# A change to a kernel

A Trainium2 kernel in Tile for eight cores. Each change is traced through the code before it is run; then its result is given, and at the end why.

## The inputs

From the reference program:

~~~python
kernel_name = 'mk_audio_tower_d1_tok_audfeat1024_r4_a91889'
~~~

The reference program's inputs, by name, type and shape, before any split over the cores:

~~~text
x: bfloat16 [64, 125, 256]
L0_tok_h0: bfloat16 [8]
L0_attn_Wq: bfloat16 [256, 256]
L0_attn_bq: bfloat16 [256]
L0_attn_Wk: bfloat16 [256, 256]
L0_attn_bk: bfloat16 [256]
L0_attn_Wv: bfloat16 [256, 256]
L0_attn_bv: bfloat16 [256]
L0_attn_Wo: bfloat16 [256, 256]
L0_attn_bo: bfloat16 [256]
L0_ffn_w_router: bfloat16 [256, 8]
L0_ffn_w1: bfloat16 [8, 256, 1024]
L0_ffn_b1: bfloat16 [8, 1024]
L0_ffn_w2: bfloat16 [8, 1024, 256]
L0_ffn_b2: bfloat16 [8, 256]
~~~

## The kernel

This version passes the check below.

~~~python
import numpy as np
import ml_dtypes
import concourse.bass as bass
import concourse.tile as tile
from concourse import mybir
from concourse.kernels.custom_comms.mesh import tile_mesh_allgather_device
from concourse.libnrt import PhysicalAddress, get_dma_mask_from_physical, logical_to_physical_core_id
BF = mybir.dt.bfloat16
F32 = mybir.dt.float32
U32 = mybir.dt.uint32
ACT = mybir.ActivationFunctionType
ALU = mybir.AluOpType
AX = mybir.AxisListType
GROUPS = [list(range(8))]
NB = 8
T = 125
S1 = 66
S = 36
NT = NB * S
C = 96
NC3 = 3
D = 256
H = 16
E = 8
HID = 1024
CAP = 768
SL = 104
NEG = -3.0e38
def input_shard_spec():
    return {"x": (("core_a", "core_b", "hbm"), None, None)}
def _consts():
    bf = ml_dtypes.bfloat16
    parts = {}
    off = 0
    def put(name, arr):
        nonlocal off
        a = np.zeros((128, arr.shape[1]), np.float32)
        a[: arr.shape[0]] = arr
        parts[name] = (off, arr.shape[1], a)
        off += arr.shape[1]
    put("ident", np.eye(128))
    idg = np.tile(np.concatenate([np.eye(C), np.zeros((C, 1))], 1), (1, NC3 * E)).astype(bf)
    put("lt", (np.arange(C)[:, None] < np.arange(C)[None, :]).astype(np.float32))
    put("iota1", np.tile(np.arange(1, 129)[None, :], (128, 1)))
    eo = np.zeros((128, 64))
    eo[:, 0:16] = 1
    eo[:, 48:64] = 1
    put("eo", eo)
    slopes = np.array([1.0 / ((2.0**8) ** (1.0 / H)) ** (k + 1) for k in range(H)], np.float32)
    hi = slopes.astype(bf).astype(np.float32)
    lo = (slopes - hi).astype(bf).astype(np.float32)
    sl = np.zeros((12, C))
    kp = np.zeros((12, 2, 4, 3, S))
    for c in range(3):
        for hf in range(2):
            r = 2 * (c * 2 + hf)
            heads = hf * 8 + (C * c + np.arange(C)) // S
            sl[r] = hi[heads]
            sl[r + 1] = lo[heads]
            kp[r : r + 2, hf, :, c, :] = np.arange(S)
    kb = np.concatenate([sl, kp.reshape(12, -1)], axis=1).astype(bf)
    cb = np.concatenate([p[2] for p in parts.values()], axis=1).astype(bf)
    offs = {k: (v[0], v[1]) for k, v in parts.items()}
    cf = np.zeros((128, 12), np.float32)
    p = np.arange(128)
    for h in range(8):
        cf[:, h] = 0.25 * (p // 16 == h)
    cf[:, 8] = 1e-5
    pm = np.zeros((8, 8, C), np.float32)
    for q in range(8):
        pm[q, :q, :] = 1.0
    cm = np.zeros((S1, 2 * (S1 + T) + T + S), np.float32)
    rr, ll = np.arange(32) // 8, np.arange(32) % 8
    rsel = (np.arange(S1)[None, :] % 4 == rr[:, None]).astype(np.float32)
    tsel = ((np.arange(T)[None, :] + 6 - 2 * rr[:, None]) % 8 == ll[:, None]).astype(np.float32)
    cm[0:32, 0:S1] = rsel
    cm[0:32, S1 : S1 + T] = tsel
    d = np.arange(T)[None, :] - 2 * np.arange(S1)[:, None] + 6
    band = ((d >= 0) & (d < 8)).astype(np.float32)
    cm[:, S1 + T : S1 + T + T] = band
    cm[:, S1 + T + T : S1 + T + T + S] = band[0:S, 0:S1].T
    return cb, offs, cf, pm, cm.astype(bf), kb, idg
def kernel(tc, ins, outs):
    nc = tc.nc
    cb_np, co, cf_np, pm_np, cm_np, kb_np, idg_np = _consts()
    cb_d = nc.inline_tensor(cb_np, name="cb_const")
    cf_d = nc.inline_tensor(cf_np, name="cf_const")
    pm_d = nc.inline_tensor(pm_np, name="pm_const")
    kb_d = nc.inline_tensor(kb_np, name="kb_const")
    idg_d = nc.inline_tensor(idg_np, name="idg_const")
    cm_d = nc.inline_tensor(cm_np, name="cm_const")
    out_flat = outs[0].rearrange("b s d -> (b s) d")
    import contextlib
    with contextlib.ExitStack() as es:
        cp = es.enter_context(tc.sbuf_pool(name="const", bufs=1))
        wk = es.enter_context(tc.sbuf_pool(name="work", bufs=1))
        rot = es.enter_context(tc.sbuf_pool(name="rot", bufs=3))
        accp = es.enter_context(tc.psum_pool(name="acc", bufs=1))
        psw = es.enter_context(tc.psum_pool(name="psw", bufs=2))
        pss = es.enter_context(tc.psum_pool(name="pss", bufs=4))
        def wps(shape, dt=F32):
            return psw.tile(shape, dt, name="w", tag="w")
        def sps(shape, dt=F32):
            return pss.tile(shape, dt, name="s", tag="s")
        h0c = cp.tile([32, 1], BF, name="h0c")
        h0 = ins["L0_tok_h0"]
        nc.scalar.dma_start(out=h0c[:], in_=h0[:].unsqueeze(0).to_broadcast([4, 8]).unsqueeze(2))
        cm = cp.tile([S1, cm_np.shape[1]], BF, name="cm")
        nc.sync.dma_start(out=cm[:], in_=cm_d[:, :])
        x_sb = cp.tile([T, NB, D], BF, name="x_sb")
        xr = ins["x"].rearrange("b t d -> t b d")
        nc.sync.dma_start(out=x_sb[:, 0:4, :], in_=xr[:, 0:4, :])
        nc.scalar.dma_start(out=x_sb[:, 4:8, :], in_=xr[:, 4:8, :])
        nc.scalar.preload_act_table_set("natural_log_exp_and_others")
        cb = cp.tile([128, cb_np.shape[1]], BF, name="cb")
        nc.sync.dma_start(out=cb[:], in_=cb_d[:, :])
        rows = cp.tile([72, 128], BF, name="rows")
        cf = cp.tile([128, 12], F32, name="cf")
        nc.gpsimd.dma_start(out=cf[:], in_=cf_d[:, :])
        for k, nm in enumerate(["bq", "bk", "bv", "bo"]):
            nc.gpsimd.dma_start(
                out=rows[64 + 2 * k : 66 + 2 * k, :],
                in_=ins["L0_attn_" + nm].rearrange("(c p) -> c p", p=128),
            )
        def K(name):
            o, n = co[name]
            return cb[:, o : o + n]
        ident = K("ident")
        def load_w(name, eng):
            t = cp.tile([128, 2, D], BF, name=name)
            eng.dma_start(out=t[:], in_=ins[name].rearrange("(k p) n -> p k n", p=128))
            return t
        kb = cp.tile([12, kb_np.shape[1]], BF, name="kb")
        nc.gpsimd.dma_start(out=kb[:], in_=kb_d[:, :])
        wq = load_w("L0_attn_Wq", nc.sync)
        wk_ = load_w("L0_attn_Wk", nc.sync)
        nc.sync.dma_start(out=rows[0:64, :], in_=ins["L0_ffn_b1"].rearrange("e (c p) -> (e c) p", p=128))
        wv = load_w("L0_attn_Wv", nc.sync)
        wo = load_w("L0_attn_Wo", nc.sync)
        wr = cp.tile([128, 2, E], BF, name="wr")
        nc.gpsimd.dma_start(out=wr[:], in_=ins["L0_ffn_w_router"].rearrange("(k p) e -> p k e", p=128))
        bo = cp.tile([1, D], BF, name="bo")
        nc.sync.dma_start(out=bo[:], in_=ins["L0_attn_bo"][:].unsqueeze(0))
        b2 = cp.tile([E, D], BF, name="b2")
        nc.sync.dma_start(out=b2[:], in_=ins["L0_ffn_b2"][:, :])
        idg_t = cp.tile([C, NC3, E, C + 1], BF, name="idg")
        nc.sync.dma_start(out=idg_t[:].rearrange("p c e n -> p (c e n)"), in_=idg_d[:, :])
        pid = nc.sync.partition_id()
        pm = cp.tile([8, C], F32, name="pm")
        nc.sync.dma_start(out=pm[:], in_=pm_d[bass.ds(pid, 1), :, :].rearrange("o r c -> (o r) c"))
        w1 = []
        w2 = []
        for e in range(E):
            a = cp.tile([128, 2, HID], BF, name=f"w1_{e}")
            nc.sync.dma_start(out=a[:], in_=ins["L0_ffn_w1"][e].rearrange("(k p) n -> p k n", p=128))
            b = cp.tile([128, 8, D], BF, name=f"w2_{e}")
            nc.sync.dma_start(out=b[:], in_=ins["L0_ffn_w2"][e].rearrange("(k p) n -> p k n", p=128))
            w1.append(a)
            w2.append(b)
        ones = cp.tile([128, 128], BF, name="ones")
        nc.vector.memset(ones[:], 1.0)
        wide = cp.tile([128, 512], BF, name="wide")
        nc.vector.memset(wide[:], 0.0)
        mpad = cp.tile([T, C + S + C], BF, name="mpad")
        nc.vector.memset(mpad[:], 0.0)
        onesd = cp.tile([128, 128], BF, name="onesd")
        nc.vector.memset(onesd[:], 1.0 / D)
        p_sb = cp.tile([C, NB, 3, 2, 64], BF, name="p_sb")
        nc.gpsimd.memset(p_sb[:, :, :, 0, S:64], 0.0)
        v_sb = cp.tile([128, 2, NB, 128], BF, name="v_sb")
        for par in range(2):
            vz = v_sb[:, par, :, :].rearrange("p b (j w) -> p (b j) w", w=32)
            nc.gpsimd.memset(vz[:, :, 16 - 16 * par : 32 - 16 * par], 0.0)
        lg = cp.tile([C, NC3, 16], F32, name="lg")
        nc.gpsimd.memset(lg[:], NEG)
        top2 = cp.tile([C, NC3, 8], F32, name="top2")
        nc.gpsimd.memset(top2[:], NEG)
        hand = contextlib.ExitStack()
        hand.enter_context(tc.manual_schedule(engines={mybir.EngineType.PE, mybir.EngineType.DVE, mybir.EngineType.Activation}))
        def warm(n):
            t = wps([128, 512])
            for _ in range(n):
                nc.tensor.matmul(t[:], ones[:], wide[:], start=True, stop=True, skip_group_check=True)
        warm(6)
        lh = wk.tile([32, S1 + S1], BF, name="lh")
        h0f = wk.tile([32, 1], F32, name="h0f")
        nc.vector.tensor_copy(h0f[:], h0c[:])
        nc.vector.tensor_scalar(lh[:], cm[0:32, 0 : 2 * S1], h0f[:, 0:1], None, ALU.mult)
        nm0 = wk.tile([T, 4], F32, name="nm0")
        nm1 = wk.tile([T, 4], F32, name="nm1")
        nmb = wk.tile([T, NB], BF, name="nmb")
        a_ps = wps([S1, T + S])
        nc.tensor.matmul(a_ps[:, 0:T], lh[:, 0:S1], cm[0:32, S1 : S1 + T], start=True, stop=True, skip_group_check=True)
        nc.tensor.matmul(a_ps[:, T : T + S], lh[:, S1 : 2 * S1], cm[0:32, 0:S], start=False, stop=True, skip_group_check=True)
        a12 = wk.tile([S1, T + S], BF, name="a12")
        nc.vector.tensor_tensor(a12[:], a_ps[:], cm[:, S1 + T : S1 + T + T + S], ALU.mult)
        warm(2)
        mt_ps = wps([T, S])
        nc.tensor.matmul(mt_ps[:], a12[:, 0:T], a12[:, T : T + S], start=True, stop=True)
        nc.vector.tensor_reduce(nm0[:, 0:2], x_sb[:, 0:2, :], axis=AX.X, op=ALU.add)
        nc.vector.tensor_copy(mpad[:, C : C + S], mt_ps[:])
        mt = mpad[:, C : C + S]
        nc.vector.tensor_reduce(nm0[:, 2:4], x_sb[:, 2:4, :], axis=AX.X, op=ALU.add)
        nc.vector.tensor_scalar(nmb[:, 0:4], nm0[:], -1.0 / D, None, ALU.mult)
        for b in range(4, 8):
            junk = rot.tile([T, D], BF, name="junk")
            nc.scalar.activation(junk[:], x_sb[:, b, :], ACT.Copy, scale=-1.0 / D, accum_out=nm1[:, b - 4 : b - 3])
        nc.vector.tensor_copy(nmb[:, 4:8], nm1[:])
        warm(2)
        accA = accp.tile([C, 2, D], F32, name="accA")
        accB = accp.tile([C, 2, D], F32, name="accB")
        def acc(c):
            return accA[:, c, :] if c < 2 else accB[:, 0, :]
        def lgp(c):
            return accB[:, 1, E * c : E * c + E]
        def residual(c):
            first = c != 1
            for b in range(NB):
                o = S * b - C * c
                if o <= -S or o >= C:
                    continue
                nc.tensor.matmul(acc(c), mpad[:, C - o : 2 * C - o], x_sb[:, b, :], start=first, stop=False, skip_group_check=True)
                first = False
        def keep_busy(n):
            for _ in range(n):
                nc.tensor.matmul(accB[:, 1, 32:D], ones[:, 0:C], wide[:, 0 : D - 32], start=False, stop=False, skip_group_check=True)
        HN = NT // 2
        xT = wk.tile([128, 2, NT], BF, name="xT")
        hTb = wk.tile([128, 2, NT], BF, name="hTb")
        hT = [sps([128, 2, 4, S]) for _ in range(2)]
        var_ps = [sps([128, HN]) for _ in range(2)]
        sqs = [rot.tile([128, 2, HN], BF, name="sq") for _ in range(2)]
        def tokens(g):
            for bb in range(4):
                for k in range(2):
                    nc.tensor.matmul(
                        hT[g][:, k, bb, :], x_sb[:, 4 * g + bb, 128 * k : 128 * k + 128], mt,
                        start=(bb + k == 0), stop=False, skip_group_check=True,
                    )
        def centre(g):
            for bb in range(4):
                b = 4 * g + bb
                for k in range(2):
                    nc.tensor.matmul(hT[g][:, k, bb, :], nmb[:, b : b + 1].to_broadcast([T, 128]), mt, start=False, stop=True, skip_group_check=True)
            nc.scalar.activation(sqs[g][:].rearrange("p k s -> p (k s)"), hT[g][:].rearrange("p k b s -> p (k b s)"), ACT.Square)
        def variance(g):
            for k in range(2):
                nc.tensor.matmul(var_ps[g][:], onesd[:], sqs[g][:, k, :], start=(k == 0), stop=(k == 1))
        lnv = [rot.tile([128, HN], F32, name="lnv") for _ in range(2)]
        rstd = [rot.tile([128, HN], F32, name="rstd") for _ in range(2)]
        def normalise(g):
            nc.scalar.activation(rstd[g][:], lnv[g][:], ACT.Exp, scale=-0.5)
            nc.vector.tensor_tensor(
                xT[:, :, HN * g : HN * g + HN],
                hT[g][:].rearrange("p k b s -> p k (b s)"),
                rstd[g][:].unsqueeze(1).to_broadcast([128, 2, HN]),
                ALU.mult,
            )
        tokens(0)
        tokens(1)
        centre(0)
        centre(1)
        variance(0)
        residual(2)
        nc.scalar.activation(lnv[0][:], var_ps[0][:], ACT.Ln, bias=cf[:, 8:9])
        variance(1)
        residual(0)
        residual(1)
        bias_ps = wps([128, 72], BF)
        nc.tensor.transpose(bias_ps[:], rows[:], ident[0:72, 0:72])
        bias = cp.tile([128, 72], F32, name="bias")
        nc.vector.tensor_copy(bias[:], bias_ps[:])
        bvo = cp.tile([128, 4], BF, name="bvo")
        nc.vector.tensor_copy(bvo[:], bias[:, 68:72])
        normalise(0)
        nc.scalar.activation(lnv[1][:], var_ps[1][:], ACT.Ln, bias=cf[:, 8:9])
        normalise(1)
        for g in range(2):
            nc.scalar.activation(hTb[:, :, HN * g : HN * g + HN], hT[g][:].rearrange("p k b s -> p k (b s)"), ACT.Copy)
        wrm = wps([128, 2, E])
        for k in range(2):
            nc.tensor.matmul(wrm[:, 0, :], onesd[:], wr[:, k, :], start=(k == 0), stop=(k == 1))
        wrc = cp.tile([128, 2, E], F32, name="wrc")
        nc.vector.tensor_tensor(wrc[:], wr[:], wrm[:, 0:1, :].to_broadcast([128, 2, E]), ALU.subtract)
        wrs = cp.tile([128, 2, 2, E], BF, name="wrs")
        nc.vector.tensor_copy(wrs[:, 0, :, :], wrc[:])
        nc.vector.tensor_tensor(wrs[:, 1, :, :], wrc[:], wrs[:, 0, :, :], ALU.subtract)
        wot_ps = wps([128, 2, 2, 128], BF)
        for i in range(2):
            for j in range(2):
                nc.tensor.transpose(wot_ps[:, j, i, :], wo[:, i, 128 * j : 128 * j + 128], ident)
        wot = cp.tile([128, 2, D], BF, name="wot")
        nc.scalar.activation(wot[:], wot_ps[:].rearrange("p j i n -> p j (i n)"), ACT.Copy)
        s_ps = []
        def open_scores(i):
            hf = i % 2
            s_ = sps([C, 4, 3, S])
            s_ps.append(s_)
            nc.tensor.matmul(
                s_[:].rearrange("p b c k -> p (b c k)"), kb[:, 0:C], kb[:, C + 432 * hf : C + 432 * hf + 432],
                start=True, stop=False, skip_group_check=True,
            )
        qT = wk.tile([128, 2, NT], BF, name="qT")
        kT = wk.tile([128, 2, NT], BF, name="kT")
        qbd = wk.tile([128, 2, NB, 8, S], BF, name="qbd")
        def project(w, hf):
            p_ = wps([128, NT])
            for k in range(2):
                nc.tensor.matmul(p_[:], w[:, k, 128 * hf : 128 * hf + 128], xT[:, k, :], start=(k == 0), stop=(k == 1))
            return p_
        def spread(h, eng):
            o = qbd[:, :, :, h, :]
            i = qT[:].rearrange("p f (b s) -> p f b s", b=NB)
            if eng is nc.scalar:
                nc.scalar.activation(o, i, ACT.Copy, scale=cf[:, h : h + 1])
            else:
                eng.tensor_scalar(o, i, cf[:, h : h + 1], None, ALU.mult)
        def scores(i):
            g, hf = i // 2, i % 2
            for bb in range(4):
                b = 4 * g + bb
                q2 = qbd[:, hf, b, :, :].rearrange("p h s -> p (h s)")
                for c in range(3):
                    nc.tensor.matmul(
                        s_ps[i][:, bb, c, :], q2[:, C * c : C * c + C], kT[:, hf, S * b : S * b + S],
                        start=False, stop=False, skip_group_check=True,
                    )
            nm = rot.tile([C, 12], BF, name="nmax")
            s3 = s_ps[i][:].rearrange("p b c k -> p (b c) k")
            nc.vector.tensor_reduce(nm[:], s3, axis=AX.X, op=ALU.max, negate=True)
            return nm
        def expo(i, nm):
            g, hf = i // 2, i % 2
            s3 = s_ps[i][:].rearrange("p b c k -> p (b c) k")
            nc.tensor.matmul(s3, ident[0:C, 0:C], nm[:].unsqueeze(2).to_broadcast([C, 12, S]), start=False, stop=True, skip_group_check=True)
            nc.scalar.activation(
                p_sb[:, 4 * g : 4 * g + 4, :, hf, 0:S].rearrange("p b c k -> p (b c) k"), s3, ACT.Exp
            )
        v_ps = []
        def values(g):
            v_ = wps([128, 4, 128])
            v_ps.append(v_)
            for bb in range(4):
                b = 4 * g + bb
                for k in range(2):
                    for hf in range(2):
                        nc.tensor.matmul(
                            v_[64 * hf : 64 * hf + S, bb, :],
                            xT[:, k, S * b : S * b + S],
                            wv[:, k, 128 * hf : 128 * hf + 128],
                            start=(k == 0), stop=(k == 1), skip_group_check=True,
                        )
        def keep_values(g, hf, par, eng):
            r = slice(64 * hf, 64 * hf + S)
            o = v_sb[r, par, 4 * g : 4 * g + 4, :].rearrange("p b (j w) -> p b j w", w=32)[:, :, :, 16 * par : 16 * par + 16]
            i = v_ps[g][r, :, :].rearrange("p b (j w) -> p b j w", w=32)[:, :, :, 16 * par : 16 * par + 16]
            if eng is nc.scalar:
                nc.scalar.activation(o, i, ACT.Copy)
            else:
                nc.vector.tensor_copy(o, i)
        pt_sb = wk.tile([128, NB, 288], BF, name="pt_sb")
        pt_ps = {}
        def turn_p(i):
            pt_ps[i] = sps([128, 2, 288], BF)
            for bb in range(2):
                for c in range(3):
                    src = p_sb[:, 2 * i + bb, c, :, :].rearrange("p h k -> p (h k)")[:, 0 : 64 + S]
                    nc.tensor.transpose(pt_ps[i][0 : 64 + S, bb, C * c : C * c + C], src, ident[0:C, 0:C])
        def keep_p(i, eng):
            o = pt_sb[0 : 64 + S, 2 * i : 2 * i + 2, :]
            if eng is nc.scalar:
                nc.scalar.activation(o, pt_ps[i][0 : 64 + S, :, :], ACT.Copy)
            else:
                nc.vector.tensor_copy(o, pt_ps[i][0 : 64 + S, :, :])
        oeo, _ = co["eo"]
        ctx = wk.tile([128, 2, NB, S], BF, name="ctx")
        xds = {}
        def context(g):
            tiles = xds[g] = []
            for hf in range(2):
                xd = (wps if g == 0 else sps)([128, 2, 4, S])
                tiles.append(xd)
                r = slice(64 * hf, 64 * hf + S)
                for j in range(4):
                    for par in range(2):
                        h = 2 * j + par
                        nc.tensor.matmul(
                            xd[32 * j : 32 * j + 32, 0, :, :],
                            cb[r, oeo + 32 * par : oeo + 32 * par + 32],
                            pt_sb[r, 4 * g : 4 * g + 4, S * h : S * h + S],
                            start=(par == 0), stop=(par == 1), skip_group_check=True,
                        )
            for hf in range(2):
                xd = tiles[hf]
                r = slice(64 * hf, 64 * hf + S)
                for bb in range(4):
                    b = 4 * g + bb
                    for j in range(4):
                        for par in range(2):
                            h = 2 * j + par
                            nc.tensor.matmul(
                                xd[32 * j : 32 * j + 32, 1, bb, :],
                                v_sb[r, par, b, 32 * j : 32 * j + 32],
                                pt_sb[r, b, S * h : S * h + S],
                                start=(par == 0), stop=(par == 1), skip_group_check=True,
                            )
        def keep_context(g):
            for hf in range(2):
                xd = xds[g][hf]
                lden = rot.tile([128, 4, S], F32, name="lden")
                nc.scalar.activation(lden[:], xd[:, 0, :, :], ACT.Ln)
                rden = rot.tile([128, 4, S], F32, name="rden")
                nc.scalar.activation(rden[:], lden[:], ACT.Exp, scale=-1.0)
                nc.vector.tensor_tensor(ctx[:, hf, 4 * g : 4 * g + 4, :], xd[:, 1, :, :], rden[:], ALU.mult)
        p_ = project(wq, 0)
        nc.scalar.activation(qT[:, 0, :], p_[:], ACT.Identity, bias=bias[:, 64:65])
        p_ = project(wq, 1)
        nc.vector.tensor_scalar(qT[:, 1, :], p_[:], bias[:, 65:66], None, ALU.add)
        for h in range(6):
            spread(h, nc.vector)
        spread(7, nc.gpsimd)
        for hf in range(2):
            p_ = project(wk_, hf)
            nc.scalar.activation(kT[:, hf, :], p_[:], ACT.Identity, bias=bias[:, 66 + hf : 67 + hf])
            if hf == 0:
                spread(6, nc.scalar)
        for i in range(4):
            open_scores(i)
        values(0)
        values(1)
        for g in range(2):
            for hf in range(2):
                for par in range(2):
                    if g + hf + par < 3:
                        keep_values(g, hf, par, nc.scalar)
        wow_ps = wps([128, 2, E])
        for i in range(2):
            for j in range(2):
                for v in range(2):
                    nc.tensor.matmul(wow_ps[:, i, :], wot[:, j, 128 * i : 128 * i + 128], wrs[:, v, j, :], start=(j == 0 and v == 0), stop=(j == 1 and v == 1), skip_group_check=True)
        wow = cp.tile([128, 2, E], BF, name="wow")
        nc.vector.tensor_copy(wow[:], wow_ps[:])
        lb_ps = wps([C, E])
        n = 0
        for k in range(2):
            for l, r in ((0, wow[:, k, :]), (2, wrs[:, 0, k, :]), (2, wrs[:, 1, k, :])):
                nc.tensor.matmul(lb_ps[:], bvo[:, l + k : l + k + 1].to_broadcast([128, C]), r, start=(n == 0), stop=(n == 5))
                n += 1
        lb = cp.tile([C, E], F32, name="lb")
        nc.vector.tensor_copy(lb[:], lb_ps[:])
        for c in range(NC3):
            for k in range(2):
                nc.tensor.matmul(lgp(c), hTb[:, k, C * c : C * c + C], wr[:, k, :], start=False, stop=False, skip_group_check=True)
        def output_bias(c):
            nc.tensor.matmul(acc(c), ones[0:1, 0:C], bo[:], start=False, stop=False, skip_group_check=True)
            for k in range(2):
                nc.tensor.matmul(acc(c), bvo[:, k : k + 1].to_broadcast([128, C]), wo[:, k, :], start=False, stop=False, skip_group_check=True)
        n0 = scores(0)
        n1 = scores(1)
        n2 = scores(2)
        expo(0, n0)
        n3 = scores(3)
        expo(1, n1)
        keep_values(1, 1, 1, nc.vector)
        output_bias(0)
        expo(2, n2)
        turn_p(0)
        turn_p(1)
        keep_p(0, nc.vector)
        expo(3, n3)
        keep_p(1, nc.vector)
        output_bias(1)
        context(0)
        turn_p(2)
        turn_p(3)
        keep_p(2, nc.vector)
        keep_p(3, nc.vector)
        output_bias(2)
        context(1)
        ctxf = ctx[:].rearrange("p h b s -> p h (b s)")
        xn = wk.tile([C, NC3, D], BF, name="xn")
        nmr = wk.tile([C, NC3], F32, name="nmr")
        stats = wk.tile([C, NC3, 6], F32, name="stats")
        mv = wk.tile([C, NC3, 2], F32, name="mv")
        ln2 = wk.tile([C, NC3], F32, name="ln2")
        rs2 = wk.tile([C, NC3], F32, name="rs2")
        mx = wk.tile([C, NC3, 8], F32, name="mx")
        rep = wk.tile([C, NC3, 16], F32, name="rep")
        selb = wk.tile([C, NC3, E], BF, name="selb")
        q1 = wk.tile([C, NC3, E], F32, name="q1")
        q1b = wk.tile([C, NC3, E], BF, name="q1b")
        olt, _ = co["lt"]
        lt = cb[0:C, olt : olt + C]
        oio, _ = co["iota1"]
        iota1 = cb[0:C, oio : oio + SL]
        pk = wk.tile([C, NC3, E, SL], BF, name="pk")
        def out_proj(c):
            for k in range(2):
                nc.tensor.matmul(acc(c), ctxf[:, k, C * c : C * c + C], wo[:, k, :], start=False, stop=(k == 1), skip_group_check=True)
        def route():
            nc.vector.tensor_tensor(
                lg[:, :, 0:E], accB[:, 1, 0 : NC3 * E].rearrange("p (c e) -> p c e", c=NC3),
                lb[:].unsqueeze(1).to_broadcast([C, NC3, E]), ALU.add,
            )
            for c in range(NC3):
                nc.vector.max(mx[:, c, :], lg[:, c, 0:E])
            stat(2)
            nc.vector.tensor_copy(top2[:, :, 0:2], mx[:, :, 0:2])
            for c in range(NC3):
                nc.vector.match_replace(rep[:, c, :], top2[:, c, :], lg[:, c, :], 3.0e38)
            nc.vector.tensor_scalar(selb[:], rep[:, :, 0:E], 1.0e38, None, ALU.is_gt)
            stat(1)
        def logits_attn(c):
            for k in range(2):
                nc.tensor.matmul(lgp(c), ctxf[:, k, C * c : C * c + C], wow[:, k, :], start=False, stop=False, skip_group_check=True)
        def stat(c):
            nc.vector.bn_stats(stats[:, c, :], acc(c))
            nc.vector.bn_aggr(mv[:, c, :], stats[:, c, :])
        def scale2(lo, hi):
            nc.scalar.activation(ln2[:, lo:hi], mv[:, lo:hi, 1], ACT.Ln, bias=cf[0:C, 8:9])
            nc.scalar.activation(rs2[:, lo:hi], ln2[:, lo:hi], ACT.Exp, scale=-0.5)
        def norm2(lo, hi):
            nc.vector.scalar_tensor_tensor(nmr[:, lo:hi], mv[:, lo:hi, 0], -1.0, rs2[:, lo:hi], ALU.mult, ALU.mult)
            for c in range(lo, hi):
                nc.scalar.activation(xn[:, c, :], acc(c), ACT.Identity, bias=nmr[:, c : c + 1], scale=rs2[:, c : c + 1])
        def place():
            pos = wps([C, NC3, E])
            n = 0
            for c in range(NC3):
                for m in range(c + 1):
                    nc.tensor.matmul(pos[:, c, :], lt if m == c else ones[0:C, 0:C], selb[:, m, :], start=(n == 0), stop=(n == 5), skip_group_check=True)
                    n += 1
            nc.vector.scalar_tensor_tensor(q1[:], pos[:], 1.0, selb[:], ALU.add, ALU.mult)
        def one_hot(dst, q, c, eng, lo, hi):
            if eng is nc.gpsimd:
                for e in range(lo, hi):
                    eng.tensor_scalar(dst[:, c, e, :], iota1, q[:, c, e : e + 1], None, ALU.is_equal)
                return
            eng.tensor_tensor(
                dst[:, c, lo:hi, :],
                iota1.unsqueeze(1).to_broadcast([C, hi - lo, SL]),
                q[:, c, lo:hi].unsqueeze(2).to_broadcast([C, hi - lo, SL]),
                ALU.is_equal,
            )
        keep_context(0)
        out_proj(0)
        stat(0)
        keep_context(1)
        scale2(0, 1)
        for c in range(NC3):
            logits_attn(c)
        out_proj(2)
        out_proj(1)
        idle = sps([128, 512])
        def rest_busy(n):
            for _ in range(n):
                nc.tensor.matmul(idle[:], ones[:], wide[:], start=True, stop=True, skip_group_check=True)
        rest_busy(4)
        route()
        scale2(1, 3)
        place()
        cnt_ps = wps([1, E])
        for c in range(NC3):
            nc.tensor.matmul(cnt_ps[:], ones[0:C, 0:1], selb[:, c, :], start=(c == 0), stop=(c == 2))
        rest_busy(3)
        cnt = wk.tile([1, E], F32, name="cnt")
        nc.vector.tensor_copy(cnt[:], cnt_ps[:])
        norm2(0, 1)
        norm2(1, 3)
        for c in range(NC3):
            one_hot(pk, q1, c, nc.vector, 0, 2)
        for c in range(NC3):
            one_hot(pk, q1, c, nc.gpsimd, 6, 8)
        for c in range(NC3):
            one_hot(pk, q1, c, nc.vector, 2, 5)
        cmx = wk.tile([1, 1], mybir.dt.int32, name="cmx")
        nc.vector.tensor_reduce(cmx[:], cnt[:], axis=AX.X, op=ALU.max)
        cnts = wk.tile([8, E], F32, name="cnts")
        tile_mesh_allgather_device(tc, cnts[:], cnt[:], "R p f -> S (R p) f", replica_groups=GROUPS)
        idg = idg_t[:]
        gkb = idg[:, :, :, C]
        gate = wk.tile([C, NC3, E], F32, name="gate")
        def gates():
            ex = wk.tile([C, NC3, E], F32, name="ex")
            nmx = wk.tile([C, NC3], F32, name="nmx")
            nc.vector.scalar_tensor_tensor(nmx[:], mx[:, :, 0], -1.0, rs2[:], ALU.mult, ALU.mult)
            for c in range(NC3):
                nc.scalar.activation(ex[:, c, :], lg[:, c, 0:E], ACT.Exp, bias=nmx[:, c : c + 1], scale=rs2[:, c : c + 1])
            nc.vector.tensor_tensor(ex[:], ex[:], selb[:], ALU.mult)
            gs = wk.tile([C, NC3], F32, name="gs")
            nc.vector.tensor_reduce(gs[:], ex[:], axis=AX.X, op=ALU.add)
            nc.vector.reciprocal(gs[:], gs[:])
            nc.vector.tensor_tensor(gate[:], ex[:], gs[:].unsqueeze(2).to_broadcast([C, NC3, E]), ALU.mult)
        def capacity():
            pre_ps = wps([C, E])
            nc.tensor.matmul(pre_ps[:], pm[:], cnts[:], start=True, stop=True)
            gpos = wk.tile([C, NC3, E], F32, name="gpos")
            nc.vector.tensor_tensor(gpos[:], q1[:], pre_ps[:].unsqueeze(1).to_broadcast([C, NC3, E]), ALU.add)
            nc.vector.scalar_tensor_tensor(gkb, gpos[:], float(CAP) + 0.5, gate[:], ALU.is_lt, ALU.mult)
        def gate_bias():
            gT_ps = wps([E, NT], BF)
            for c in range(NC3):
                nc.tensor.transpose(gT_ps[:, C * c : C * c + C], gkb[:, c, :], ident[0:C, 0:C])
            gT = wk.tile([E, NT], BF, name="gT")
            nc.vector.tensor_copy(gT[:], gT_ps[:])
            for c in range(NC3):
                nc.tensor.matmul(acc(c), gT[:, C * c : C * c + C], b2[:], start=False, stop=False, skip_group_check=True)
        def expert_pass(pk, experts, groups, last=None):
            n = len(experts)
            xgs = []
            st = {}
            def gather(lo, hi):
                xg = rot.tile([128, 2, hi - lo, SL], BF, name="xg")
                for e in range(lo, hi):
                    xgs.append(xg[:, :, e - lo, :])
                for k in range(2):
                    xg_ps = sps([128, (hi - lo) * SL])
                    for c in range(NC3):
                        nc.tensor.matmul(
                            xg_ps[:], xn[:, c, 128 * k : 128 * k + 128], pk[:, c, lo:hi, :].rearrange("p e s -> p (e s)"),
                            start=(c == 0), stop=(c == 2),
                        )
                    dst = xg[:, k, :, :].rearrange("p e s -> p (e s)")
                    if k == 0:
                        nc.scalar.activation(dst, xg_ps[:], ACT.Copy)
                    else:
                        nc.vector.tensor_copy(dst, xg_ps[:])
            def up(e):
                hid = rot.tile([128, 8, SL], BF, name="hid")
                for half in range(2):
                    h_ps = sps([128, 4, SL])
                    for cc in range(4):
                        ch = 4 * half + cc
                        for k in range(2):
                            nc.tensor.matmul(
                                h_ps[:, cc, :], experts[e][0][:, k, 128 * ch : 128 * ch + 128], xgs[e][:, k, :],
                                start=(k == 0), stop=(k == 1),
                            )
                    for cc in range(4):
                        ch = 4 * half + cc
                        bcol = experts[e][2][:, ch : ch + 1]
                        if cc % 2 == 0:
                            nc.scalar.activation(hid[:, ch, :], h_ps[:, cc, :], ACT.Relu, bias=bcol)
                        else:
                            nc.vector.tensor_scalar(hid[:, ch, :], h_ps[:, cc, :], bcol, 0.0, ALU.add, ALU.max)
                st[e] = [hid]
            def turn(e):
                pt_ps = wps([SL, NC3, C + 1])
                for c in range(NC3):
                    nc.tensor.matmul(pt_ps[:, c, :], pk[:, c, e, :], experts[e][3][:, c, :], start=True, stop=True, skip_group_check=True)
                pkT = rot.tile([SL, NC3, C], BF, name="pkT")
                nc.vector.tensor_copy(pkT[:], pt_ps[:, :, 0:C])
                gcol = rot.tile([SL, 1], F32, name="gcol")
                nc.vector.tensor_reduce(gcol[:], pt_ps[:, :, C], axis=AX.X, op=ALU.add)
                st[e] += [pkT, gcol]
            def down(e):
                hid, _, gcol = st[e]
                o_ps = wps([SL, D])
                for ch in range(8):
                    nc.tensor.matmul(o_ps[:], hid[:, ch, :], experts[e][1][:, ch, :], start=(ch == 0), stop=(ch == 7), skip_group_check=True)
                o_sb = rot.tile([SL, D], BF, name="o_sb")
                nc.scalar.activation(o_sb[:], o_ps[:], ACT.Copy, scale=gcol[:, 0:1])
                st[e].append(o_sb)
            def combine(e):
                _, pkT, _, o_sb = st[e]
                for c in range(NC3):
                    nc.tensor.matmul(acc(c), pkT[:, c, :], o_sb[:], start=False, stop=False, skip_group_check=True)
            gather(*groups[0])
            up(0)
            if n > 1:
                gather(*groups[1])
                gates()
                up(1)
                capacity()
            turn(0)
            for e in range(1, n + 1):
                down(e - 1)
                if e < n:
                    turn(e)
                if e == 1:
                    if n > 1:
                        gate_bias()
                if e == 1 and n > 1:
                    for c in range(NC3):
                        one_hot(pk, q1, c, nc.vector, 5, 6)
                if e == 2 and n > 2:
                    gather(*groups[2])
                if e + 1 < n:
                    up(e + 1)
                if e == n and last is not None:
                    last()
                combine(e - 1)
        def overflow():
            over = nc.values_load(cmx[0:1, 0:1], min_val=0, max_val=NT)
            with tc.If(over > SL):
                gko = wk.tile([C, NC3, E], BF, name="gko")
                nc.vector.tensor_copy(gko[:], gkb)
                with tc.For_i(0, E, 1) as ie:
                    w1o = wk.tile([128, 2, HID], BF, name="w1o")
                    nc.sync.dma_start(out=w1o[:], in_=ins["L0_ffn_w1"][bass.ds(ie, 1), :, :].rearrange("o (k p) n -> p (o k) n", p=128))
                    w2o = wk.tile([128, 8, D], BF, name="w2o")
                    nc.sync.dma_start(out=w2o[:], in_=ins["L0_ffn_w2"][bass.ds(ie, 1), :, :].rearrange("o (k p) n -> p (o k) n", p=128))
                    qo = wk.tile([C, NC3, 1], F32, name="qo")
                    nc.vector.tensor_copy(qo[:], q1[:, :, bass.ds(ie, 1)])
                    nc.vector.tensor_copy(gkb[:, :, 0:1], gko[:, :, bass.ds(ie, 1)])
                    bo_ = wk.tile([128, 8], F32, name="bo_")
                    nc.vector.tensor_copy(bo_[:], bias[:, bass.ds(ie * 8, 8)])
                    pko = wk.tile([C, NC3, 1, SL], BF, name="pko")
                    for _ in range(2):
                        nc.vector.tensor_scalar(qo[:], qo[:], -float(SL), None, ALU.add)
                        for c in range(NC3):
                            one_hot(pko, qo, c, nc.vector, 0, 1)
                        expert_pass(pko, [(w1o, w2o, bo_, idg[:, :, 0, :])], [(0, 1)])
        every_expert = [(w1[e], w2[e], bias[:, 8 * e : 8 * e + 8], idg[:, :, e, :]) for e in range(E)]
        expert_pass(pk, every_expert, [(0, 2), (2, 5), (5, 8)], overflow)
        y = wk.tile([C, NC3, D], BF, name="y")
        every = wk.tile([C, NC3, 8, D], BF, name="every")
        out_c = out_flat.rearrange("(r c p) d -> c p r d", r=8, c=NC3)
        def route_to_zero(arm):
            rank = arm.logical % 8
            phys = [logical_to_physical_core_id(arm.logical - rank + r, arm.node_id_4 & 1, trn_type="TRN2") for r in range(8)]
            masks = [get_dma_mask_from_physical(phys[r], phys[0]) for r in range(8)]
            return rank, PhysicalAddress.from_phys(phys[0], node_id=arm.node_id_4), masks
        for c in range(NC3):
            if c == 1:
                nc.vector.tensor_copy(y[:, c, :], acc(c))
            else:
                nc.scalar.activation(y[:, c, :], acc(c), ACT.Copy)
        hand.close()
        with tc.collective(replica_groups=GROUPS, shared_outs=[every[:]], sems=NC3) as cc:
            for arm in tc.SwitchCoreId([mybir.EngineType.Pool, mybir.EngineType.SP], n=256):
                rank, pa, masks = route_to_zero(arm)
                if rank:
                    for c in range(NC3):
                        cc.remote_dma(
                            every[:, c, rank, :], y[:, c, :], remote_sem=cc.sems[c],
                            pid=pa.pnc, routing_id=pa.rid, dma_engine_mask=masks[rank],
                        )
                else:
                    cc.wait_entry_barrier(synchronizes=[every[:]])
                    nc.sync.dma_start(out=out_flat[0:NT, :].rearrange("(c p) d -> p c d", p=C), in_=y[:])
                    total = sum(bin(m).count("1") for m in masks[1:])
                    for c in range(NC3):
                        cc.wait_inc(cc.sems[c], total, acquire=[every[:, c, 1:8, :]])
                        nc.sync.dma_start(out=out_c[c][:, 1:8, :], in_=every[:, c, 1:8, :])
~~~

## The check

Each version is built for the chip and then run in the instruction-level simulator with its race detector on. The run must end, and the outputs must be finite and agree with the reference within bounds. A version can fail by a data race, a semaphore race, a deadlock, NaN or inf, wrong values, a read of memory that it has not written, or a refusal by the build. The simulator fills memory that was never written with NaN and refuses most reads of bytes that still belong to an earlier tile. Tile gives a tile its slot at its first write; tiles of one tag take their slots in the order in which the code first writes them, while other ready work may be reordered; a deadlock over slots is found when the kernel is built. The race detector takes semaphore waits and drains, with what follows from them, as order. Queue order serves between TensorE's matmuls and transposes, except in the row-tile case below; on another engine it does not order a compute instruction's write after an earlier compute instruction's read, whatever the distance. It also counts as data races, when nothing orders them, two engines on one PSUM bank and 32-partition quadrant, reads included; two matmuls from different row tiles of one tiling mode into one bank and quadrant; and two Pool instructions in which different Q7 cores both read or both write the same 16 partitions, the cores being counted from each operand's start partition. A wait on an engine's compute instruction covers its earlier compute instructions. Most reads of SBUF or PSUM bytes last written under another tensor's name are refused, padding included.

## Change 1, to the kernel above

~~~diff
--- before.py
+++ after.py
@@ -210,20 +210,17 @@
         accA = accp.tile([C, 2, D], F32, name="accA")
         accB = accp.tile([C, 2, D], F32, name="accB")
         def acc(c):
-            return accA[:, c, :] if c < 2 else accB[:, 0, :]
+            return accA[:, c - 1, :] if c else accB[:, 0, :]
         def lgp(c):
             return accB[:, 1, E * c : E * c + E]
         def residual(c):
-            first = c != 1
+            first = c != 2
             for b in range(NB):
                 o = S * b - C * c
                 if o <= -S or o >= C:
                     continue
                 nc.tensor.matmul(acc(c), mpad[:, C - o : 2 * C - o], x_sb[:, b, :], start=first, stop=False, skip_group_check=True)
                 first = False
-        def keep_busy(n):
-            for _ in range(n):
-                nc.tensor.matmul(accB[:, 1, 32:D], ones[:, 0:C], wide[:, 0 : D - 32], start=False, stop=False, skip_group_check=True)
         HN = NT // 2
         xT = wk.tile([128, 2, NT], BF, name="xT")
         hTb = wk.tile([128, 2, NT], BF, name="hTb")
@@ -260,44 +257,29 @@
         tokens(1)
         centre(0)
         centre(1)
+        warm(1)
         variance(0)
-        residual(2)
+        residual(0)
         nc.scalar.activation(lnv[0][:], var_ps[0][:], ACT.Ln, bias=cf[:, 8:9])
         variance(1)
-        residual(0)
         residual(1)
+        residual(2)
         bias_ps = wps([128, 72], BF)
         nc.tensor.transpose(bias_ps[:], rows[:], ident[0:72, 0:72])
+        normalise(0)
+        nc.scalar.activation(lnv[1][:], var_ps[1][:], ACT.Ln, bias=cf[:, 8:9])
+        normalise(1)
         bias = cp.tile([128, 72], F32, name="bias")
         nc.vector.tensor_copy(bias[:], bias_ps[:])
         bvo = cp.tile([128, 4], BF, name="bvo")
         nc.vector.tensor_copy(bvo[:], bias[:, 68:72])
-        normalise(0)
-        nc.scalar.activation(lnv[1][:], var_ps[1][:], ACT.Ln, bias=cf[:, 8:9])
-        normalise(1)
+        warm(2)
         for g in range(2):
             nc.scalar.activation(hTb[:, :, HN * g : HN * g + HN], hT[g][:].rearrange("p k b s -> p k (b s)"), ACT.Copy)
-        wrm = wps([128, 2, E])
-        for k in range(2):
-            nc.tensor.matmul(wrm[:, 0, :], onesd[:], wr[:, k, :], start=(k == 0), stop=(k == 1))
-        wrc = cp.tile([128, 2, E], F32, name="wrc")
-        nc.vector.tensor_tensor(wrc[:], wr[:], wrm[:, 0:1, :].to_broadcast([128, 2, E]), ALU.subtract)
-        wrs = cp.tile([128, 2, 2, E], BF, name="wrs")
-        nc.vector.tensor_copy(wrs[:, 0, :, :], wrc[:])
-        nc.vector.tensor_tensor(wrs[:, 1, :, :], wrc[:], wrs[:, 0, :, :], ALU.subtract)
-        wot_ps = wps([128, 2, 2, 128], BF)
-        for i in range(2):
-            for j in range(2):
-                nc.tensor.transpose(wot_ps[:, j, i, :], wo[:, i, 128 * j : 128 * j + 128], ident)
-        wot = cp.tile([128, 2, D], BF, name="wot")
-        nc.scalar.activation(wot[:], wot_ps[:].rearrange("p j i n -> p j (i n)"), ACT.Copy)
         s_ps = []
         def open_scores(i):
-            hf = i % 2
-            s_ = sps([C, 4, 3, S])
-            s_ps.append(s_)
             nc.tensor.matmul(
-                s_[:].rearrange("p b c k -> p (b c k)"), kb[:, 0:C], kb[:, C + 432 * hf : C + 432 * hf + 432],
+                s_ps[i][:].rearrange("p b c k -> p (b c k)"), kb[:, 0:C], kb[:, C + 432 * (i % 2) : C + 432 * (i % 2) + 432],
                 start=True, stop=False, skip_group_check=True,
             )
         qT = wk.tile([128, 2, NT], BF, name="qT")
@@ -412,6 +394,10 @@
                 rden = rot.tile([128, 4, S], F32, name="rden")
                 nc.scalar.activation(rden[:], lden[:], ACT.Exp, scale=-1.0)
                 nc.vector.tensor_tensor(ctx[:, hf, 4 * g : 4 * g + 4, :], xd[:, 1, :, :], rden[:], ALU.mult)
+        for i in range(4):
+            s_ps.append(sps([C, 4, 3, S]))
+        open_scores(2)
+        open_scores(3)
         p_ = project(wq, 0)
         nc.scalar.activation(qT[:, 0, :], p_[:], ACT.Identity, bias=bias[:, 64:65])
         p_ = project(wq, 1)
@@ -419,20 +405,53 @@
         for h in range(6):
             spread(h, nc.vector)
         spread(7, nc.gpsimd)
+        open_scores(0)
         for hf in range(2):
             p_ = project(wk_, hf)
             nc.scalar.activation(kT[:, hf, :], p_[:], ACT.Identity, bias=bias[:, 66 + hf : 67 + hf])
             if hf == 0:
                 spread(6, nc.scalar)
-        for i in range(4):
-            open_scores(i)
+        open_scores(1)
+        def output_bias(c):
+            nc.tensor.matmul(acc(c), ones[0:1, 0:C], bo[:], start=False, stop=False, skip_group_check=True)
+            for k in range(2):
+                nc.tensor.matmul(acc(c), bvo[:, k : k + 1].to_broadcast([128, C]), wo[:, k, :], start=False, stop=False, skip_group_check=True)
         values(0)
+        output_bias(0)
+        output_bias(1)
+        for hf in range(2):
+            for par in range(2):
+                keep_values(0, hf, par, nc.scalar)
+        n0 = scores(0)
+        n1 = scores(1)
+        n2 = scores(2)
+        expo(0, n0)
+        n3 = scores(3)
+        expo(1, n1)
         values(1)
-        for g in range(2):
-            for hf in range(2):
-                for par in range(2):
-                    if g + hf + par < 3:
-                        keep_values(g, hf, par, nc.scalar)
+        for hf in range(2):
+            for par in range(2):
+                keep_values(1, hf, par, nc.scalar if hf else nc.vector)
+        expo(2, n2)
+        turn_p(0)
+        turn_p(1)
+        keep_p(0, nc.vector)
+        expo(3, n3)
+        keep_p(1, nc.vector)
+        wrm = wps([128, 2, E])
+        for k in range(2):
+            nc.tensor.matmul(wrm[:, 0, :], onesd[:], wr[:, k, :], start=(k == 0), stop=(k == 1))
+        wrc = cp.tile([128, 2, E], F32, name="wrc")
+        nc.vector.tensor_tensor(wrc[:], wr[:], wrm[:, 0:1, :].to_broadcast([128, 2, E]), ALU.subtract)
+        wrs = cp.tile([128, 2, 2, E], BF, name="wrs")
+        nc.vector.tensor_copy(wrs[:, 0, :, :], wrc[:])
+        nc.vector.tensor_tensor(wrs[:, 1, :, :], wrc[:], wrs[:, 0, :, :], ALU.subtract)
+        wot_ps = wps([128, 2, 2, 128], BF)
+        for i in range(2):
+            for j in range(2):
+                nc.tensor.transpose(wot_ps[:, j, i, :], wo[:, i, 128 * j : 128 * j + 128], ident)
+        wot = cp.tile([128, 2, D], BF, name="wot")
+        nc.scalar.activation(wot[:], wot_ps[:].rearrange("p j i n -> p j (i n)"), ACT.Copy)
         wow_ps = wps([128, 2, E])
         for i in range(2):
             for j in range(2):
@@ -440,6 +459,11 @@
                     nc.tensor.matmul(wow_ps[:, i, :], wot[:, j, 128 * i : 128 * i + 128], wrs[:, v, j, :], start=(j == 0 and v == 0), stop=(j == 1 and v == 1), skip_group_check=True)
         wow = cp.tile([128, 2, E], BF, name="wow")
         nc.vector.tensor_copy(wow[:], wow_ps[:])
+        context(0)
+        turn_p(2)
+        turn_p(3)
+        keep_p(2, nc.vector)
+        keep_p(3, nc.vector)
         lb_ps = wps([C, E])
         n = 0
         for k in range(2):
@@ -451,30 +475,6 @@
         for c in range(NC3):
             for k in range(2):
                 nc.tensor.matmul(lgp(c), hTb[:, k, C * c : C * c + C], wr[:, k, :], start=False, stop=False, skip_group_check=True)
-        def output_bias(c):
-            nc.tensor.matmul(acc(c), ones[0:1, 0:C], bo[:], start=False, stop=False, skip_group_check=True)
-            for k in range(2):
-                nc.tensor.matmul(acc(c), bvo[:, k : k + 1].to_broadcast([128, C]), wo[:, k, :], start=False, stop=False, skip_group_check=True)
-        n0 = scores(0)
-        n1 = scores(1)
-        n2 = scores(2)
-        expo(0, n0)
-        n3 = scores(3)
-        expo(1, n1)
-        keep_values(1, 1, 1, nc.vector)
-        output_bias(0)
-        expo(2, n2)
-        turn_p(0)
-        turn_p(1)
-        keep_p(0, nc.vector)
-        expo(3, n3)
-        keep_p(1, nc.vector)
-        output_bias(1)
-        context(0)
-        turn_p(2)
-        turn_p(3)
-        keep_p(2, nc.vector)
-        keep_p(3, nc.vector)
         output_bias(2)
         context(1)
         ctxf = ctx[:].rearrange("p h b s -> p h (b s)")
@@ -504,12 +504,12 @@
             )
             for c in range(NC3):
                 nc.vector.max(mx[:, c, :], lg[:, c, 0:E])
-            stat(2)
+            stat(1)
             nc.vector.tensor_copy(top2[:, :, 0:2], mx[:, :, 0:2])
             for c in range(NC3):
                 nc.vector.match_replace(rep[:, c, :], top2[:, c, :], lg[:, c, :], 3.0e38)
             nc.vector.tensor_scalar(selb[:], rep[:, :, 0:E], 1.0e38, None, ALU.is_gt)
-            stat(1)
+            stat(2)
         def logits_attn(c):
             for k in range(2):
                 nc.tensor.matmul(lgp(c), ctxf[:, k, C * c : C * c + C], wow[:, k, :], start=False, stop=False, skip_group_check=True)
@@ -547,10 +547,11 @@
         stat(0)
         keep_context(1)
         scale2(0, 1)
+        norm2(0, 1)
         for c in range(NC3):
             logits_attn(c)
+        out_proj(1)
         out_proj(2)
-        out_proj(1)
         idle = sps([128, 512])
         def rest_busy(n):
             for _ in range(n):
@@ -565,14 +566,11 @@
         rest_busy(3)
         cnt = wk.tile([1, E], F32, name="cnt")
         nc.vector.tensor_copy(cnt[:], cnt_ps[:])
-        norm2(0, 1)
         norm2(1, 3)
         for c in range(NC3):
             one_hot(pk, q1, c, nc.vector, 0, 2)
         for c in range(NC3):
-            one_hot(pk, q1, c, nc.gpsimd, 6, 8)
-        for c in range(NC3):
-            one_hot(pk, q1, c, nc.vector, 2, 5)
+            one_hot(pk, q1, c, nc.gpsimd, 4, 8)
         cmx = wk.tile([1, 1], mybir.dt.int32, name="cmx")
         nc.vector.tensor_reduce(cmx[:], cnt[:], axis=AX.X, op=ALU.max)
         cnts = wk.tile([8, E], F32, name="cnts")
@@ -666,11 +664,14 @@
                 for c in range(NC3):
                     nc.tensor.matmul(acc(c), pkT[:, c, :], o_sb[:], start=False, stop=False, skip_group_check=True)
             gather(*groups[0])
+            if n > 1:
+                for c in range(NC3):
+                    one_hot(pk, q1, c, nc.vector, 2, 4)
             up(0)
             if n > 1:
-                gather(*groups[1])
                 gates()
                 up(1)
+                gather(*groups[1])
                 capacity()
             turn(0)
             for e in range(1, n + 1):
@@ -680,9 +681,6 @@
                 if e == 1:
                     if n > 1:
                         gate_bias()
-                if e == 1 and n > 1:
-                    for c in range(NC3):
-                        one_hot(pk, q1, c, nc.vector, 5, 6)
                 if e == 2 and n > 2:
                     gather(*groups[2])
                 if e + 1 < n:
@@ -712,7 +710,7 @@
                             one_hot(pko, qo, c, nc.vector, 0, 1)
                         expert_pass(pko, [(w1o, w2o, bo_, idg[:, :, 0, :])], [(0, 1)])
         every_expert = [(w1[e], w2[e], bias[:, 8 * e : 8 * e + 8], idg[:, :, e, :]) for e in range(E)]
-        expert_pass(pk, every_expert, [(0, 2), (2, 5), (5, 8)], overflow)
+        expert_pass(pk, every_expert, [(0, 2), (2, 4), (4, 8)], overflow)
         y = wk.tile([C, NC3, D], BF, name="y")
         every = wk.tile([C, NC3, 8, D], BF, name="every")
         out_c = out_flat.rearrange("(r c p) d -> c p r d", r=8, c=NC3)
~~~

### Trace

1. Hunks in order.
 - `acc(c)`: c=0 moves to accB[:,0], c=1,2 to accA[:,0:2]. `residual` has `first = c != 2`. `keep_busy` goes.
 - An added `warm(1)`, residual order 0,1,2, normalise ahead of the bias copy, an added `warm(2)` (tag "w").
 - The wrm/wrc/wrs/wot block moves from before the projections to after `keep_p(1)` ("w").
 - `open_scores` writes `s_ps[i]`, tiles made earlier; first writes run 2,3,0,1 ("s").
 - `values(1)` and its `keep_values` move among the scores ("w"), `output_bias(0)` and `output_bias(1)` ahead of them.
 - wow follows wot; then `context(0)`, turn_p/keep_p 2 and 3, then `lb_ps` ("w").
 - stat(1) and stat(2) swap, norm2(0,1) moves up, out_proj order becomes 0,1,2.
 - Expert groups become (0,2),(2,4),(4,8), with one_hot split to match.

2. Accumulator banks: do the written bits still work? `residual(0)` opens bank B with start=True on its first matmul. `residual(1)` opens bank A with start=True. `residual(2)` starts with first=False on accA[:,1,:], columns whose bits residual(1) cleared, so its first write overwrites and later ones add. The lgp columns accB[:,1,0:24] are first written after residual(0) cleared them; no later start=True hits either bank. The Trainium skill's PSUM page says clearing covers the whole bank and not the data, which fits this use. Closed.

3. keep_busy had no caller in the printed code, so removing it changes nothing. The first warm(1) and warm(2) tiles have no reader beyond PE, so they free after their matmuls. bias_ps is read by the bias copy after normalise(1); that depends on Ln and Exp, not on a later "w" tile. Closed.

4. "s" slots: four. hT0, hT1, var0, var1 come first. s_ps[2] and s_ps[3] can take the var slots after both Ln; s_ps[0] and s_ps[1] the hT slots after normalise and the hTb copies, which precede qT on Activation. Does turn_p(1), ahead of expo(3), starve? Allocation is from a free pool. Before turn_p(0), expo(0), expo(1) and expo(2) have been issued, so three score tiles can free; two are needed. turn_p(2) and turn_p(3) then use those of s_ps[2] and s_ps[3]. context(1) takes two more once keep_p(0) and keep_p(1) are done. Closed.

5. "w" slots: `psw` has bufs=2. Every tile from the projections to `lb_ps`, in write order:
 - wq0, wq1, wk0, wk1: each freed by one Activation or DVE read issued soon after.
 - v_ps[0]: freed by four keep_values on Activation, before expo(0).
 - v_ps[1]: freed by two on DVE and two on Activation, before expo(2).
 - wrm: freed by the wrc subtract on DVE.
 - wot_ps: freed by the wot copy on Activation.
 - wow_ps: freed by the wow copy on DVE.
 - xd for hf=0 and xd for hf=1 in `context(0)`: `xd = (wps if g == 0 else sps)([128, 2, 4, S])`. Two tiles, both slots.
 - lb_ps: `lb_ps = wps([C, E])`, a third "w" tile after those two.

6. When are the two xd tiles freed? Their readers are in `keep_context(0)`: Activation's `nc.scalar.activation(lden[:], xd[:, 0, :, :], ACT.Ln)` and DVE's `nc.vector.tensor_tensor(ctx[...], xd[:, 1, :, :], rden[:], ALU.mult)`. The call stands after `context(1)`, well after the lb block. Both xd tiles stay held until that DVE multiply has run for each hf.

7. Could the multiply run before lb_ps is written? The region lies under `tc.manual_schedule(engines={PE, DVE, Activation})`, which fixes those three engines to code order. On DVE the order after the wow copy is keep_p(2), keep_p(3), `nc.vector.tensor_copy(lb[:], lb_ps[:])`, and then the multiply of keep_context(0). Nothing between frees xd. Activation can run Ln and Exp early, since its previous instruction is the wot copy, but those do not release a tile that DVE must still read.

8. The chain, by hand: the first lb_ps matmul on PE (n=0, start=True) needs one of two "w" slots; those are xd[0] and xd[1]. Their release waits on the DVE multiplies. The multiplies stand behind the lb copy on DVE. The lb copy waits on the sixth lb_ps matmul (n=5). That stands behind the first, which has no slot. A cycle.

9. Why did the earlier code escape? There lb_ps was written and copied before `context(0)`, so the two xd tiles were followed by no "w" tile until place(), which comes after keep_context(0). The moved block is what places lb_ps within the interval. The count of held slots is 2 of 2, with no slack: accA, accB, two psw and four pss fill all eight banks.

10. Remaining places. stat(0) and norm2(0,1) read accB and logits_attn writes it: same bank across engines, which Tile orders. nmr for c=0 is written before the Identity. acc(0) is complete after out_proj(0). gather(4,8) makes 4*104=416 fp32 = 1664 bytes, within one bank. pk columns are written by DVE for 0–1 and 2–3, by Pool for 4–7: all eight, each before its gather in code order. xgs indexes: up(2) and up(3) use group 1, up(4) at e=3 uses group 2, gathered at e=2. Closed.

11. Weighing: the arithmetic, flags and groupings hold, but the "w" tag needs a third live tile while both slots wait on DVE work queued behind that tile's reader. It holds on every schedule that keeps code order on PE and DVE, and would be found at build. The forecast is a deadlock over slots, at lb_ps after context(0).

Verdict before the run: it deadlocks (chance of passing: 4 in 100).

### Result

The version deadlocked.

~~~text
concourse.bass_interp.DeadlockException: Deadlock detected!
Tile w_613 (needed by I-614, InstMatmult from kernel.py::471) is waiting for a slot of tag 'w' (without tag= or offset=, a tile's tag is its name) of pool 'psw' (bufs=2); all of that tag's slots are held by w_515, w_524.
If the tiles on a line above must be live at the same time, raise bufs= for their tag or give some of them another tag.
Core 0, ins I-615, InstMatmult from kernel.py::471 deadlocked waiting for instruction I-614, InstMatmult from kernel.py::471 to start in instruction I-615
Core 0, ins I-616, InstMatmult from kernel.py::471 deadlocked waiting for instruction I-615, InstMatmult from kernel.py::471 to start in instruction I-616
Core 0, ins I-621, InstTensorCopy from kernel.py::474 deadlocked waiting for instruction I-619, InstMatmult from kernel.py::471 to complete in instruction I-621
Core 0, ins I-622, InstMatmult from kernel.py::477 deadlocked waiting for instruction I-619, InstMatmult from kernel.py::471 to start in instruction I-622
Core 0, ins I-623, InstMatmult from kernel.py::477 deadlocked waiting for instruction I-622, InstMatmult from kernel.py::477 to start in instruction I-623
Core 0, ins I-624, InstMatmult from kernel.py::477 deadlocked waiting for instruction I-623, InstMatmult from kernel.py::477 to start in instruction I-624
Core 0, ins I-625, InstMatmult from kernel.py::477 deadlocked waiting for instruction I-624, InstMatmult from kernels/tile
~~~

## Trying a fix

Steps 5 to 8 found this fault. `w_613`, needed by I-614 at line 471, is `lb_ps`; its holders `w_515` and `w_524` are the two `xd` tiles of `context(0)`. The lb block must finish before `context(0)`; a third buffer has no bank.

~~~diff
--- before.py
+++ after.py
@@ -460,9 +460,4 @@
         wow = cp.tile([128, 2, E], BF, name="wow")
         nc.vector.tensor_copy(wow[:], wow_ps[:])
-        context(0)
-        turn_p(2)
-        turn_p(3)
-        keep_p(2, nc.vector)
-        keep_p(3, nc.vector)
         lb_ps = wps([C, E])
         n = 0
@@ -473,4 +468,9 @@
         lb = cp.tile([C, E], F32, name="lb")
         nc.vector.tensor_copy(lb[:], lb_ps[:])
+        context(0)
+        turn_p(2)
+        turn_p(3)
+        keep_p(2, nc.vector)
+        keep_p(3, nc.vector)
         for c in range(NC3):
             for k in range(2):
~~~

`lb_ps` now takes a free "w" slot and its DVE copy precedes `context(0)`. The two `xd` tiles follow `wow_ps` and `lb_ps`, both released by earlier copies; the next "w" tile is `pos`, behind `keep_context(0)`. The "s" order is unchanged, with score slots free for the turns. The accumulator flags and the split of `pk` recount correctly. What remains is a second fault that the build-time deadlock hid, in the many moved blocks; none is visible. Chance of passing: 88 in 100.

The patched version passed the check.

The run confirms that the patched version builds and passes; it was not run on a chip. The patch cures the slot cycle for the check and gives up only the change's placing of `context(0)` and turns 2 and 3 ahead of the lb block. "The lb block must finish before `context(0)`" is too strong: by the printed code it could also stand after `keep_context(0)`, ahead of `route()`. No run tested that, nor any hunk alone.

## Why change 1 failed

A tile of a full tag can be written only once an earlier holder's last use has run, and that use must not wait, directly or through a queue kept in code order, on a use of the new tile. Here the last use of each `xd` tile is a DVE multiply that stands behind the copy out of `lb_ps`. The slot rule comes from the check and its message, the queue order from `manual_schedule`. Before the change, `lb_ps` was written and copied ahead of `context(0)`, and no further "w" tile came until `place()`, after `keep_context(0)`.

On a chip. The build stops while the instructions are being ordered, so no program exists and nothing reaches a chip.

The trace in hindsight. The forecast was right. Steps 5 to 8 decided it and hold, and step 4 holds as well: in code order three score tiles can free before `turn_p(0)`, and two are needed. Step 7's reliance on code order agrees with the PE chain in the message; the DVE multiply is not in the printed message, and its place behind the lb copy is read from the code. The patched version passes with the rest of the change kept, which agrees with the steps that closed the accumulator flags, the "s" slots and the expert groups, though no run tested those hunks alone.

To carry over. When a block that takes a tile of a shared tag is moved in a hand-ordered region, count the tiles of that tag live at its new place, and check that a slot can be released without waiting, directly or through a queue, on a write or a read of the moved tile.
